# A change to a kernel

A Trainium2 kernel in raw Bass. Each change is traced through the code before it is run; then its result is given, and at the end why.

## The inputs

The reference program's inputs, by name, type and shape:

~~~text
L0_attn_x: float32 [8, 256, 256]
L0_attn_w_qkv: float32 [768, 256]
L0_attn_w_lr: float32 [6, 256]
L0_attn_w_o: float32 [256, 256]
L0_attn_w0: float32 [2, 128, 128]
L0_attn_w1: float32 [2, 128, 128]
L0_attn_w2: float32 [2, 128, 128]
L0_attn_o_norm_w: float32 [128]
L0_ffn_gate_w: float32 [16, 256]
L0_ffn_w13: float32 [16, 352, 256]
L0_ffn_w2: float32 [16, 256, 176]
L0_ffn_sw13: float32 [704, 256]
L0_ffn_sw2: float32 [256, 352]
L0_c: float32 [8, 256]
L0_wmod: float32 [256, 1536]
~~~

## The kernel

This version passes the check below. Parts that the changes do not touch are left out, as marked.

~~~python
import math
import struct
from contextlib import ExitStack
import concourse.bass as bass
from concourse import mybir
F32 = mybir.dt.float32
F32R = mybir.dt.float32r
BF16 = mybir.dt.bfloat16
ALU = mybir.AluOpType
ACT = mybir.ActivationFunctionType
AX = mybir.AxisListType
P = 128
B, L, D = 8, 256, 256
T = B * L
NT = T // P
TPB = L // P
BLK = 512
NBLK = T // BLK
KC = D // P
NH, HD = 2, 128
QKV = 3 * D
NLR = 3 * NH
NMAT = B * NH * 3
MPG = BLK // P
NGRP = NMAT // MPG
E, I, TOPK = 16, 176, 6
IS = 2 * I
ROWS = E * I + IS
CH = -(-ROWS // P)
CPG = 5
NWG = CH // CPG
EARLY = 2
COMBINE_AT = (3, 8)
LAG = 3
SHARED = -(-IS // P)
assert SHARED * P + E * I == CH * P
WCOLS = KC * 2 * P + D
LN_EPS = 1e-5
L2_EPS = 1e-5
BASE_LR = 0.01
BASE_LR_INV = BASE_LR + math.log(-math.expm1(-BASE_LR))
NS_COEFFS = [(4.0848, -6.8946, 2.927), (3.9505, -6.3029, 2.6377), (3.7418, -5.5913, 2.3037),
             (2.8769, -3.1427, 1.2046), (2.8366, -3.0525, 1.2012)]
NS_STEPS = len(NS_COEFFS)
SA, CA, GA, SB_, CB, GB = range(6)
LG0 = BLK // 4
def as_bf16(v):
    bits = struct.unpack("<I", struct.pack("<f", v))[0]
    bits = (bits + 0x7FFF + ((bits >> 16) & 1)) & 0xFFFF0000
    return struct.unpack("<f", struct.pack("<I", bits))[0]
NS = [tuple(as_bf16(v) for v in abc) for abc in NS_COEFFS]
def build(nc, x_d, c_d, wmod_d, qkvw_d, w02_d, w1_d, wnat_d, wo_d, onw_d, gate_d, ident_d, moew_d, comb_d, out_d):
    ctx = ExitStack()
    with ctx:
        def sem(name):
            return ctx.enter_context(nc.semaphore(name))
        top = [(nc.sbuf_base + 63) // 64 * 64]
        def region(nbytes):
            at = top[0]
            top[0] = at + (nbytes + 63) // 64 * 64
            assert top[0] <= nc.sbuf_usable_end, top[0] - nc.sbuf_usable_end
            return at
        def at(name, shape, dt, offset):
            return nc.alloc_sbuf_tensor_at(name, shape, dt, offset=offset)
        def sb(name, shape, dt):
            n = 1
            for s in shape[1:]:
                n *= s
            return at(name, shape, dt, region(n * (2 if dt == BF16 else 4)))
# ... lines 70 to 79 left out
        R_tmp = region(32768)
# ... lines 81 to 89 left out
        X = at("X", [P, NMAT, P], BF16, R_q)
        WT = at("WT", [P, NMAT, P], F32, R_kT)
# ... lines 92 to 99 left out
        def carve(start, names):
            made, where = [], start
            for name, shape, dt in names:
                n = 2 if dt == BF16 else 4
                for s in shape[1:]:
                    n *= s
                made.append(at(name, shape, dt, where))
                where += (n + 31) // 32 * 32
            return made, where
        (wmod, xn, sq, ohot, garow, gaab, gasg, woT, wnat), end = carve(R_tmp, [
            ("wmod", [P, KC, 6 * D], F32), ("xn", [P, 4, D], F32), ("sq", [P, 2, BLK], F32), ("ohot", [B, B, P], F32),
            ("garow", [B, D], F32), ("gaab", [B, D], F32), ("gasg", [B, D], F32), ("woT", [P, NH, D], F32), ("wnat", [P, 6, P], F32)])
        assert end <= R_wo
        (h1hi, h1lo, qkvw, qkvhi), end = carve(R_dw, [
            ("h1hi", [P, 2, KC, L], F32R), ("h1lo", [P, 2, KC, L], F32R),
            ("qkvw", [P, KC, QKV + NLR], F32), ("qkvhi", [P, KC, QKV + NLR], F32R)])
        assert end <= R_tmp
        qkvlo = at("qkvlo", [P, KC, QKV + NLR], F32R, R_dw + 8 * KC * L * 2)
        names = [(f"{n}{i}", [P, 4, P], F32) for i in range(2) for n in ("s_", "hid", "dhb", "dgb", "kl0", "kl2", "vl1")]
        tb, end = carve(R_tmp, names + [("sg", [P, 4, P], F32), ("u", [P, 4, P], F32)])
        assert end <= R_wo
        s_sb, hid, dhb, dgb, kl0, kl2, vl1 = ([tb[i], tb[7 + i]] for i in range(7))
        sg, u = tb[14], tb[15]
        (XT, Ar, Br), end = carve(R_tmp, [
            ("XT", [P, NMAT, P], BF16), ("Ar", [P, 2, BLK], BF16), ("Br", [P, 2, BLK], BF16)])
        assert end <= R_wo
        (g_sb, gh, osq, oT), end = carve(R_tmp, [
            ("g_sb", [P, 2, NH, L], F32), ("gh", [P, 2, NH, L], F32), ("osq", [P, 2, NH, L], F32), ("oT", [P, 2, NH, L], F32)])
        assert end <= R_tmp + 20480
        (ex, pe, top8, rep, msk, cmb), end = carve(R_kT, [
            ("ex", [P, NT, E], F32), ("pe", [P, NT, E + 2], F32), ("top8", [P, NT, 8], F32),
            ("rep", [P, NT, E + 2], F32), ("msk", [P, NT, E], F32), ("cmb", [P, NT, E], F32)])
        assert end <= R_kT + 10240
        (sgm, am, pm), end = carve(R_kT + 10240, [("sgm", [P, 2, BLK], F32), ("am", [P, 2, BLK], F32), ("pm", [P, 3, BLK], F32)])
        assert end <= R_x1T
        (ahi, alo, cw), end = carve(R_tmp, [
            ("ahi", [P, 4, BLK], F32R), ("alo", [P, 3, BLK], F32R), ("cw", [P, 3, BLK], F32)])
        assert end <= R_tmp + 20480
        (raw,), end = carve(R_tmp + 20480, [("raw", [P, 2, WCOLS], F32)])
        assert end <= R_wo
        ident = sb("ident", [P, P], F32)
# ... lines 141 to 172 left out
        fss = sb("fss", [P, NMAT], F32)
# ... lines 174 to 188 left out
        banks = [ctx.enter_context(nc.psum_tensor(f"ps{i}", [P, 2 * BLK], F32)) for i in range(4)]
        def bank(i):
            return banks[i // 2][:, (i % 2) * BLK:(i % 2 + 1) * BLK]
        S = {n: sem(n) for n in (
            "ld_xa", "ld_xb", "ld_xc", "ld_mod", "ld_mod2", "ld_id", "ld_qkv", "ld_c", "ld_wn", "ld_w", "ld_raw0", "ld_raw1", "st_out",
            "const", "silu_c", "mod_ps", "mod_sb", "mod_ok", "ohot_ok", "ga_ps", "ga_sb", "ga_ok", "wo_ok", "gb_ps", "gb_done", "wn_ss", "wn_ok",
            "stat1", "agg1", "var1", "rs_ok", "xn_ok", "tr_ps", "h1_ok", "h1_hi", "h1_lo", "qw_hi", "qw_lo",
            "qkv_ps", "qk_sb", "v_sb", "sq_ok", "ss_ok", "nrm_k", "nrm_q", "nrm_e", "nrm_ok", "sc_k", "sc_q", "at_ps", "at_sb_a", "at_sb_v",
            "lr_z", "lr_e", "lr_c", "lr_ok",
            "up_ps", "sig", "b_sg", "b_u", "b_ds", "b_dhb", "b_hid", "b_t", "b_dg", "b_kl", "b_vl", "dw_ps", "dw_sb",
            "xb_ok", "f_ss",
            "f_ps", "f_sum", "f_norm", "f_b", "f_inv", "x_init", "t0_ps", "t0_a", "t0_v", "t_ps", "t_sb", "a_ps", "a_sb", "b_ps", "b_sb", "x_ps", "x_sb",
            "w_ok", "wt_ps", "wt_sb", "rss_ok", "ws_chain", "w_scale",
            "gh_ps", "g_ok", "gh_ok", "o_ps", "o_ok", "osq_ok", "oss_ps", "oss_v", "rr_ok", "y_ps", "x1a", "x1_ok",
            "x1t_ps", "x1t_ok", "stat2", "agg2", "var2", "rs2_ok", "xn2_ok", "tr2_ps", "h2_ok", "hi_ok", "lo_ok",
            "lg_ps", "rt", "rt_sub", "rt_ex", "cmb_ok", "cmb_ps", "combT_ok", "st_comb", "ld_cw0", "ld_cw1", "ld_cw2",
            "w_hi", "w_prep", "e_up", "e_sg", "e_a", "e_p", "e_hi", "e_lo", "e_dn", "y_acc")}
        block = ctx.enter_context(nc.Block())
        def bc(ap, n):
            return ap.to_broadcast(list(ap.shape[:-1]) + [n])
        def gate_ps(i):
            return up_bank(i)[:, :, 0, :]
        def hid_ps(i):
            return up_bank(i)[:, :, 1, :]
        def up_bank(i):
            return banks[i][:, :].rearrange("p (m g d) -> p m g d", m=4, g=2)
        def dh_ps(i):
            return bank(4 + i).rearrange("p (m d) -> p m d", d=P)
        def xt_ps(m):
            return bank(6 + m % 2).bitcast(BF16)[:, 0:BLK].rearrange("p (a d) -> p a d", d=P)
        FIRST_T = [4, 5, 2, 3, 6, 7, 4, 5, 6, 7, 6, 7]
        def first_xt_ps(g):
            return bank(FIRST_T[g]).bitcast(BF16)[:, 0:BLK].rearrange("p (a d) -> p a d", d=P)
        def frob_ps(b):
            return bank(7)[:, 3 * P:3 * P + 6] if b < B - 2 else bank(3)[:, 0:6]
        NU = NWG * NBLK * CPG
        def unit(n):
            wg, blk, c = n // (NBLK * CPG), n // CPG % NBLK, n % CPG
            return wg, blk, c, slice(blk * BLK, (blk + 1) * BLK)
        def is_shared(n):
            return unit(n)[0] * CPG + unit(n)[2] < SHARED
        routed = [n for n in range(NU) if not is_shared(n)]
        turn = {n: k for k, n in enumerate(routed)}
        pieces = []
# ... lines 233 to 237 left out
        def gate_bank(n):
            return bank((2, 4, 0)[n % 3])
        def lin_bank(n):
            return bank((3, 5, 1)[n % 3])
        def comb_ps(half, i):
            n = COMBINE_AT[half] + 1
            return (gate_bank(n), lin_bank(n))[i][0:E, :]
# ... lines 245 to 254 left out
            def weights(j):
                if j >= 2:
                    sp.wait_ge(S["w_prep"], j - 1)
                sp.dma_start(raw[:, j % 2, :], moew_d[:, j, :]).then_inc(S[f"ld_raw{j % 2}"], 16)
# ... lines 259 to 285 left out
        def _(po):
# ... lines 287 to 290 left out
            def inverse_deviation(blk):
                po.wait_ge(S["var1"], blk + 1)
                po.tensor_tensor(rstd[:, blk * 4:blk * 4 + 4], var2[:, blk * 4:blk * 4 + 4], mhalf[:, :], ALU.pow).then_inc(S["rs_ok"], 1)
            def h1_low(b):
                po.wait_ge(S["h1_hi"], b + 1)
                if b >= 2:
                    po.wait_ge(S["qkv_ps"], TPB * (b - 1))
                po.tensor_tensor(h1lo[:, b % 2, :, :], h1T[:, b % 2, :, :], h1hi[:, b % 2, :, :].bitcast(F32), ALU.subtract).then_inc(S["h1_lo"], 1)
# ... lines 299 to 320 left out
            def frobenius(b):
                m = slice(6 * b, 6 * b + 6)
                po.wait_ge(S["f_sum"], b + 1)
                po.tensor_tensor(fnb[:, m], fsum[:, m], half[:, 0:6], ALU.pow).then_inc(S["f_norm"], 1)
                po.wait_ge(S["f_norm"], b + 1)
                po.tensor_scalar(fnb[:, m], fnb[:, m], 1e-7, None, ALU.add).then_inc(S["f_b"], 1)
            def key_rates(b):
                i, t = b % 2, b * TPB
                if b >= 2:
                    po.wait_ge(S["dw_ps"], b - 1)
                for h in range(NH):
                    for dst, j in ((kl0, 0), (kl2, 2)):
                        out = dst[i][:, :, :].rearrange("p (t h) d -> p t h d", h=NH)[:, :, h, :]
                        po.tensor_tensor(out, qk[:, NH + h, t:t + TPB, :], bc(lr[:, t:t + TPB, 3 * h + j:3 * h + j + 1], P),
                                         ALU.mult).then_inc(S["b_kl"], 1)
            def gate_slope(b):
                po.wait_ge(S["b_u"], b + 1)
                po.tensor_tensor(u[:, :, :], s_sb[b % 2][:, :, :], u[:, :, :], ALU.subtract).then_inc(S["b_ds"], 1)
# ... lines 339 to 349 left out
            def split_weights(j):
                wg, c = divmod(j, CPG)
                if c == 0:
                    if wg == 0:
                        po.wait_ge(S["x_init"], B)
                        po.wait_ge(S["dw_ps"], B)
                    elif wg == 1:
# ... lines 357 to 367 left out
            for g in range(NGRP):
                po.wait_ge(S["x_sb"], NGRP * (NS_STEPS - 1) + g + 1)
                wv = dw[:, g * MPG:(g + 1) * MPG, :]
                po.tensor_tensor(wv, wv, X[:, g * MPG:(g + 1) * MPG, :], ALU.add).then_inc(S["w_ok"], 1)
            def row_scales(b):
                m = slice(6 * b, 6 * b + 6)
                po.wait_ge(S["rss_ok"], 6 * (b + 1))
                po.tensor_tensor(rowsn[:, m], rows[:, m], half[:, 0:6], ALU.pow).then_inc(S["ws_chain"], 1)
                po.wait_ge(S["ws_chain"], 3 * b + 1)
                po.tensor_scalar(rowsi[:, m], rowsn[:, m], L2_EPS, None, ALU.add).then_inc(S["ws_chain"], 1)
                po.wait_ge(S["ws_chain"], 3 * b + 2)
                po.tensor_tensor(rowsn[:, m], rowsi[:, m], mone[:, :], ALU.pow).then_inc(S["ws_chain"], 1)
                po.wait_ge(S["ws_chain"], 3 * b + 3)
                po.tensor_tensor(wsc[:, b, :], rowsn[:, m], wnorm[:, :], ALU.mult).then_inc(S["w_scale"], 1)
# ... lines 382 to 395 left out
        def _(ac):
# ... lines 397 to 403 left out
            def h1_out(b):
                ac.wait_ge(S["tr_ps"], b + 1)
                if b >= 2:
                    ac.wait_ge(S["h1_lo"], b - 1)
                for c in range(KC):
                    ac.activation(h1T[:, b % 2, c, :], bank(b % 2)[:, c * L:(c + 1) * L], ACT.Identity,
                                  scale=modc[:, CA, c, b:b + 1], bias=modc[:, SA, c, b:b + 1]).then_inc(S["h1_ok"], 1)
                ac.wait_ge(S["h1_ok"], KC * (b + 1))
                if b >= 2:
                    ac.wait_ge(S["qkv_ps"], TPB * (b - 1))
                ac.activation(h1hi[:, b % 2, :, :], h1T[:, b % 2, :, :], ACT.Copy).then_inc(S["h1_hi"], 1)
            def turned_out(blk, kind):
                for h in range(NH):
                    n = blk * 6 + kind * NH + h
                    ac.wait_ge(S["at_ps"], n + 1)
                    dst = (vT, kT)[kind]
                    ac.activation(dst[:, h, blk * BLK:(blk + 1) * BLK], bank(2 + n % 2), ACT.Copy).then_inc(S["at_sb_a"], 1)
            def sigmoid(b):
                i = b % 2
                ac.wait_ge(S["up_ps"], b + 1)
                if b >= 2:
                    ac.wait_ge(S["b_ds"], b - 1)
                ac.activation(s_sb[i][:, :, :], gate_ps(i), ACT.Sigmoid, bias=zero[:, :]).then_inc(S["sig"], 1)
# ... lines 427 to 458 left out
            ac.wait_ge(S["lr_ok"], 1)
            def sum_out(b):
                ac.wait_ge(S["f_ps"], b + 1)
                ac.activation(fsum[:, 6 * b:6 * b + 6], frob_ps(b), ACT.Copy).then_inc(S["f_sum"], 1)
            def first_turned(g):
                ac.wait_ge(S["t0_ps"], g + 1)
                ac.activation(XT[:, g * MPG:(g + 1) * MPG, :], first_xt_ps(g), ACT.Copy).then_inc(S["t0_a"], 1)
            def grads_out(b):
                for h in range(NH):
                    m = b * 6 + h * 3
                    if h == 0:
                        ac.wait_ge(S["dw_ps"], b + 1)
                    ac.activation(dw[:, m:m + 3, :], bank(6 + h)[:, 0:3 * P].rearrange("p (a d) -> p a d", d=P),
                                  ACT.Copy).then_inc(S["dw_sb"], 1)
            def grad_squares(b):
                ac.wait_ge(S["xb_ok"], b + 1)
                for m in range(b * 6, b * 6 + 6):
                    if m:
                        ac.wait_ge(S["f_ss"], m)
                    ac.activation(junk[:, :], X[:, m, :], ACT.Square, bias=zero[:, :], accum_out=fss[:, m:m + 1]).then_inc(S["f_ss"], 1)
            for b in range(B):
                i, t = b % 2, b * TPB
# ... lines 481 to 485 left out
                    for h in range(NH):
                        ac.activation(vl1[i][:, tl * NH + h, :], v[:, h, t + tl, :], ACT.Copy,
                                      scale=lr[:, t + tl, 3 * h + 1:3 * h + 2]).then_inc(S["b_vl"], 1)
                if b >= 2:
                    grad_squares(b - 2)
                if b >= 1:
                    grads_out(b - 1)
                if b >= 3:
                    sum_out(b - 3)
            grad_squares(B - 2)
            grads_out(B - 1)
            sum_out(B - 3)
            for g in (0, 2):
                first_turned(g)
            sum_out(B - 2)
            first_turned(4)
            grad_squares(B - 1)
            sum_out(B - 1)
            for g in (6, 8):
                first_turned(g)
            for r in range(NGRP * NS_STEPS + 2):
                n = r
                if n < NGRP * NS_STEPS:
                    ac.wait_ge(S["a_ps"], n + 1)
                    if n >= 2:
                        ac.wait_ge(S["b_sb"], n - 1)
                    ac.activation(Ar[:, n % 2, :], bank(n % 2), ACT.Copy, scale=NS[n // NGRP][1]).then_inc(S["a_sb"], 1)
                if r == 2:
                    first_turned(10)
                n = r - 2
                if n >= 0:
                    g = n % NGRP
                    ac.wait_ge(S["x_ps"], n + 1)
                    ac.activation(X[:, g * MPG:(g + 1) * MPG, :], bank(4 + n % 2).rearrange("p (a d) -> p a d", d=P),
                                  ACT.Copy).then_inc(S["x_sb"], 1)
            def row_squares(b):
                ac.wait_ge(S["w_ok"], (6 * b + 5) // MPG + 1)
                for m in range(6 * b, 6 * b + 6):
                    if m:
                        ac.wait_ge(S["rss_ok"], m)
                    ac.activation(junk[:, :], dw[:, m, :], ACT.Square, bias=zero[:, :], accum_out=rows[:, m:m + 1]).then_inc(S["rss_ok"], 1)
            def exponentials(half):
                tiles = slice(half * (NT // 2), (half + 1) * (NT // 2))
                ac.wait_ge(S["rt_sub"], half + 1)
                ac.activation(ex[:, tiles, :], ex[:, tiles, :], ACT.Exp, bias=zero[:, :]).then_inc(S["rt_ex"], 1)
            def combine_out(half):
                ac.wait_ge(S["cmb_ps"], half + 1)
                for i in range(2):
                    blk = 2 * half + i
                    ac.activation(combT[:, blk * BLK:(blk + 1) * BLK], comb_ps(half, i), ACT.Copy).then_inc(S["combT_ok"], 1)
            def gate_out(b):
                ac.wait_ge(S["gh_ps"], b + 1)
                ac.wait_ge(S["w_scale"], b + 1)
                if b >= 2:
                    ac.wait_ge(S["gh_ok"], NH * (b - 1))
                for h in range(NH):
                    ac.activation(g_sb[:, b % 2, h, :], bank(2)[:, h * L:(h + 1) * L], ACT.Silu,
                                  scale=wsc[:, b, 3 * h:3 * h + 1], bias=zero[:, :]).then_inc(S["g_ok"], 1)
# ... lines 544 to 575 left out
            def high(n):
                ac.wait_ge(S["e_p"], n + 1)
                if n >= 4:
                    ac.wait_ge(S["e_dn"], n - 3)
                ac.activation(ahi[:, n % 4, :], pm[:, n % 3, :], ACT.Copy).then_inc(S["e_hi"], 1)
# ... lines 581 to 593 left out
        def _(pe_):
            mm = pe_.matmul
            def modulation(js):
                for j in js:
                    for c in range(KC):
                        for kc in range(KC):
                            last = mm(bank(3)[:, (j * KC + c) * B:(j * KC + c + 1) * B],
                                      wmod[:, kc, j * D + c * P:j * D + (c + 1) * P], scT[:, kc, :], start=(kc == 0), stop=(kc == KC - 1))
                last.then_inc(S["mod_ps"], 1)
            def xn_turned(b):
                pe_.wait_ge(S["xn_ok"], TPB * (b + 1))
                if b >= 2:
                    pe_.wait_ge(S["h1_ok"], KC * (b - 1))
                for c in range(KC):
                    for tl in range(TPB):
                        last = pe_.transpose(bank(b % 2)[:, c * L + tl * P:c * L + (tl + 1) * P], xn[:, (b * TPB + tl) % 4, c * P:(c + 1) * P], ident[:, :])
                last.then_inc(S["tr_ps"], 1)
            def gate_spread(b):
                pe_.wait_ge(S["ga_ok"], 4)
                pe_.wait_ge(S["ohot_ok"], 1)
                if b < 2:
                    pe_.wait_ge(S["mod_sb"], 3)
                else:
                    pe_.wait_ge(S["gb_done"], b - 1)
                mm(bank(2 + b % 2)[:, 0:D], ohot[:, b, :], garow[:, :], start=True, stop=True).then_inc(S["gb_ps"], 1)
            def turned(blk, kind):
                if kind == 0:
                    pe_.wait_ge(S["v_sb"], 2 * 4 * (blk + 1))
                else:
                    pe_.wait_ge(S["sc_k"] if kind == 1 else S["sc_q"], 4 * (blk + 1))
                for h in range(NH):
                    n = blk * 6 + kind * NH + h
# ... lines 626 to 636 left out
            def fast_up(b):
# ... lines 638 to 646 left out
                else:
                    pe_.wait_ge(S["b_dg"], b - 1)
                for tl in range(TPB):
                    for h in range(NH):
# ... lines 651 to 693 left out
            def grads(b):
                i = b % 2
                pe_.wait_ge(S["b_dg"], b + 1)
                pe_.wait_ge(S["b_kl"], 4 * (b + 1))
                pe_.wait_ge(S["b_vl"], 4 * (b + 1))
                if b >= 1:
                    pe_.wait_ge(S["dw_sb"], NH * b)
                for h in range(NH):
                    for j, (left, right) in enumerate(((dgb, kl0), (vl1, hid), (dhb, kl2))):
                        for tl in range(TPB):
                            last = mm(bank(6 + h)[:, j * P:(j + 1) * P], left[i][:, tl * NH + h, :], right[i][:, tl * NH + h, :],
                                      start=(tl == 0), stop=(tl == TPB - 1))
                last.then_inc(S["dw_ps"], 1)
            def frob_sums(b):
                pe_.wait_ge(S["f_ss"], 6 * (b + 1))
                mm(frob_ps(b), ones[:, :], fss[:, 6 * b:6 * b + 6], start=True, stop=True).then_inc(S["f_ps"], 1)
            def first_turn(g):
                pe_.wait_ge(S["x_init"], (4 * g + 3) // 6 + 1)
                for before in range(g):
                    if FIRST_T[before] == FIRST_T[g]:
                        pe_.wait_ge(S["t0_v" if before % 2 else "t0_a"], before // 2 + 1)
                for a in range(MPG):
                    last = pe_.transpose(first_xt_ps(g)[:, a, :], X[:, g * MPG + a, :], identb[:, :])
                last.then_inc(S["t0_ps"], 1)
            pe_.wait_ge(S["const"], 7 + NS_STEPS)
            for b in range(1, B + 1):
                if b < B:
                    fast_up(b)
                if b >= 3:
                    pe_.wait_ge(S["dw_sb"], NH * (b - 1))
                    if b >= 4:
                        pe_.wait_ge(S["f_sum"], b - 3)
                    frob_sums(b - 3)
                grads(b - 1)
            for g in range(9):
                if g == 4:
                    pe_.wait_ge(S["dw_sb"], NH * B)
                    pe_.wait_ge(S["f_sum"], B - 2)
                    pe_.wait_ge(S["t0_v"], 2)
                    frob_sums(B - 2)
                first_turn(g)
            pe_.wait_ge(S["f_sum"], B - 1)
            frob_sums(B - 1)
            NR = NGRP * NS_STEPS
            for r in range(NR + 4):
                n = r
                if n < NR:
                    g = n % NGRP
                    if n >= NGRP:
                        pe_.wait_ge(S["t_sb"], n + 1 - NGRP)
                    else:
                        pe_.wait_ge(S["t0_v" if n % 2 else "t0_a"], n // 2 + 1)
                    if n >= 2:
                        pe_.wait_ge(S["a_sb"], n - 1)
                    for a in range(MPG):
                        XTm = XT[:, g * MPG + a, :]
                        last = mm(bank(n % 2)[:, a * P:(a + 1) * P], XTm, XTm, start=True, stop=True)
                    last.then_inc(S["a_ps"], 1)
                n = r - 1
                if r in (1, 2, 3):
                    first_turn(8 + r)
                if 0 <= n < NR:
                    pe_.wait_ge(S["a_sb"], n + 1)
                    if n >= 2:
                        pe_.wait_ge(S["b_sb"], n - 1)
                    elif n == 1:
                        pe_.wait_ge(S["f_sum"], B)
                    for a in range(MPG):
                        Am = Ar[:, n % 2, a * P:(a + 1) * P]
                        last = mm(bank(2 + n % 2)[:, a * P:(a + 1) * P], Am, Am, start=True, stop=True)
                    last.then_inc(S["b_ps"], 1)
                n = r - 2
                if 0 <= n < NR:
                    g = n % NGRP
                    pe_.wait_ge(S["b_sb"], n + 1)
                    if n >= 2:
                        pe_.wait_ge(S["x_sb"], n - 1)
                    for a in range(MPG):
                        o = bank(4 + n % 2)[:, a * P:(a + 1) * P]
                        Xm = X[:, g * MPG + a, :]
                        mm(o, aI[:, n // NGRP, :], Xm, start=True, stop=False)
                        last = mm(o, Br[:, n % 2, a * P:(a + 1) * P], Xm, start=False, stop=True)
                    last.then_inc(S["x_ps"], 1)
                n = r - 3
                if 0 <= n < NR - NGRP:
                    g, m = n % NGRP, NGRP + n
                    pe_.wait_ge(S["x_sb"], n + 1)
                    if n >= 2:
                        pe_.wait_ge(S["t_sb"], n - 1)
                    else:
                        pe_.wait_ge(S["t0_v" if n else "t0_a"], 6)
                    for a in range(MPG):
                        last = pe_.transpose(xt_ps(m)[:, a, :], X[:, g * MPG + a, :], identb[:, :])
                    last.then_inc(S["t_ps"], 1)
                n = r - 4
                if n >= NR - NGRP:
                    g = n % NGRP
                    pe_.wait_ge(S["w_ok"], g + 1)
                    if g >= 2:
                        pe_.wait_ge(S["wt_sb"], g - 1)
                    else:
                        pe_.wait_ge(S["t_sb"], NR - NGRP)
                    for a in range(MPG):
                        last = pe_.transpose(bank(6 + g % 2)[:, a * P:(a + 1) * P], dw[:, g * MPG + a, :], ident[:, :])
# ... lines 798 to 800 left out
            def gate_hidden(b):
                if b >= 1:
                    pe_.wait_ge(S["gh_ok"], NH * b)
                for h in range(NH):
                    for o, j in ((bank(2), 0), (bank(3), 2)):
                        last = mm(o[:, h * L:(h + 1) * L], WT[:, b * 6 + 3 * h + j, :], qT[:, h, b * L:(b + 1) * L], start=True, stop=True)
                last.then_inc(S["gh_ps"], 1)
            def outputs(b):
                pe_.wait_ge(S["gh_ok"], NH * (b + 1))
                if b >= 1:
                    pe_.wait_ge(S["o_ok"], NH * b)
                for h in range(NH):
                    last = mm(bank(4)[:, h * L:(h + 1) * L], WT[:, b * 6 + 3 * h + 1, :], gh[:, b % 2, h, :], start=True, stop=True)
                last.then_inc(S["o_ps"], 1)
# ... lines 815 to 898 left out
            def combine_turned(half):
                pe_.wait_ge(S["cmb_ok"], half + 1)
                n = COMBINE_AT[half] + 1
                if n >= 3:
                    pe_.wait_ge(S["e_p"], n - 2)
                for i in range(2):
                    for a in range(4):
                        last = pe_.transpose(comb_ps(half, i)[:, a * P:(a + 1) * P], cmb[:, half * (NT // 2) + 4 * i + a, :], ident[:, :])
                last.then_inc(S["cmb_ps"], 1)
# ... lines 908 to 918 left out
        def _(ve):
# ... lines 920 to 925 left out
            def stats(blk):
                for t in range(blk * 4, blk * 4 + 4):
                    ve.bn_stats(st[:, t, :], x[:, t, :]).then_inc(S["stat1"], 1)
                for t in range(blk * 4, blk * 4 + 4):
                    ve.wait_ge(S["stat1"], t + 1)
                    ve.bn_aggr(mv[:, t, :], st[:, t, :]).then_inc(S["agg1"], 1)
                ve.wait_ge(S["agg1"], 4 * (blk + 1))
                ve.tensor_scalar(var2[:, blk * 4:blk * 4 + 4], mv[:, blk * 4:blk * 4 + 4, 1], LN_EPS, None, ALU.add).then_inc(S["var1"], 1)
            def normalise(b):
                ve.wait_ge(S["rs_ok"], b * TPB // 4 + 1)
                if b >= 2:
                    ve.wait_ge(S["tr_ps"], b - 1)
                for t in range(b * TPB, (b + 1) * TPB):
                    ve.tensor_scalar(xn[:, t % 4, :], x[:, t, :], mv[:, t, 0:1], rstd[:, t:t + 1], ALU.subtract, ALU.mult).then_inc(S["xn_ok"], 1)
            def gate_of(dst, src, mag, sign, done, base):
                ve.scalar_tensor_tensor(out=mag, in0=src, scalar=-1.0, in1=src, op0=ALU.mult, op1=ALU.max).then_inc(done, 1)
                ve.tensor_scalar(sign, src, 0.0, 2.0, ALU.is_ge, ALU.mult).then_inc(done, 1)
                ve.wait_ge(done, base + 2)
                ve.tensor_scalar(mag, mag, 0.25, None, ALU.max).then_inc(done, 1)
                ve.wait_ge(done, base + 3)
                ve.scalar_tensor_tensor(out=dst, in0=sign, scalar=-1.0, in1=mag, op0=ALU.add, op1=ALU.mult).then_inc(done, 1)
            def gate_rows(b):
                ve.wait_ge(S["gb_ps"], b + 1)
                for h in range(NH):
                    last = ve.tensor_tensor(wog[:, b, h, :], bank(2 + b % 2)[:, 0:D], woT[:, h, :], ALU.mult)
                last.then_inc(S["gb_done"], 1)
            def q_out(blk):
                for h in range(NH):
                    n = blk * 6 + 2 * NH + h
                    ve.wait_ge(S["at_ps"], n + 1)
                    ve.tensor_copy(qT[:, h, blk * BLK:(blk + 1) * BLK], bank(2 + n % 2)).then_inc(S["at_sb_v"], 1)
            def scale_k(blk):
                tiles = slice(blk * 4, blk * 4 + 4)
                for i, (part, ready) in enumerate(((slice(NH, 2 * NH), "nrm_k"), (slice(0, NH), "nrm_q"))):
                    n = 2 * blk + i + 1
                    ve.wait_ge(S[ready], blk + 1)
                    ve.tensor_scalar(qkn[:, part, tiles], qkn[:, part, tiles], L2_EPS, None, ALU.add).then_inc(S["nrm_e"], 1)
                    ve.wait_ge(S["nrm_e"], n)
                    ve.reciprocal(rn[:, part, tiles], qkn[:, part, tiles]).then_inc(S["nrm_ok"], 1)
# ... lines 965 to 974 left out
            ve.wait_ge(S["mod_sb"], 1)
            ve.tensor_scalar(modc[:, CA, :, :], modc[:, CA, :, :], 1.0, None, ALU.add).then_inc(S["mod_ok"], 1)
            normalise(0)
            normalise(1)
# ... lines 979 to 984 left out
            for t in range(NT):
# ... lines 986 to 992 left out
                ve.wait_ge(S["sq_ok"], t + 1)
                ve.tensor_reduce(ss[:, :, t], sq[:, t % 2, :].rearrange("p (a d) -> p a d", d=P), AX.X, ALU.add).then_inc(S["ss_ok"], 1)
                if t == 0:
                    ve.wait_ge(S["ld_id"], 16)
# ... lines 997 to 1001 left out
                    ve.wait_ge(S["mod_sb"], 2)
                    ve.tensor_scalar(modc[:, CB, :, :], modc[:, CB, :, :], 1.0, None, ALU.add).then_inc(S["mod_sb"], 1)
                    gate_of(modc[:, GB, :, :], modc[:, GB, :, :], gab[:, :, :], gsg[:, :, :], S["mod_sb"], 3)
                    ve.wait_ge(S["ga_sb"], 1)
# ... lines 1006 to 1023 left out
            def through_gate(b):
                i = b % 2
                ve.wait_ge(S["sig"], b + 1)
                if b >= 2:
                    ve.wait_ge(S["dw_ps"], b - 1)
                if b >= 1:
                    ve.wait_ge(S["b_dg"], b)
                ve.tensor_tensor(sg[:, :, :], s_sb[i][:, :, :], gate_ps(i), ALU.mult).then_inc(S["b_sg"], 1)
                ve.wait_ge(S["b_sg"], b + 1)
                ve.scalar_tensor_tensor(out=u[:, :, :], in0=s_sb[i][:, :, :], scalar=-1.0, in1=sg[:, :, :], op0=ALU.add, op1=ALU.mult).then_inc(S["b_u"], 1)
                ve.tensor_tensor(hid[i][:, :, :], sg[:, :, :], hid_ps(i), ALU.mult).then_inc(S["b_hid"], 1)
                ve.tensor_tensor(dhb[i][:, :, :], sg[:, :, :], dh_ps(i), ALU.mult).then_inc(S["b_dhb"], 1)
            ve.wait_ge(S["v_sb"], 2 * NT)
            ve.tensor_scalar(lrz[:, :, :], lrz[:, :, :], BASE_LR_INV, None, ALU.add).then_inc(S["lr_z"], 1)
            ve.wait_ge(S["lr_z"], 1)
            ve.scalar_tensor_tensor(out=lra[:, :, :], in0=lrz[:, :, :], scalar=-1.0, in1=lrz[:, :, :], op0=ALU.mult, op1=ALU.max).then_inc(S["lr_z"], 1)
# ... lines 1040 to 1044 left out
            def step(ins):
                nonlocal n_c
                n_c += 1
                ins.then_inc(S["lr_c"], 1)
                ve.wait_ge(S["lr_c"], n_c)
# ... lines 1050 to 1057 left out
            step(ve.tensor_scalar(lrz[:, :, :], lrz[:, :, :], 0.0, None, ALU.max))
            ve.scalar_tensor_tensor(out=lr[:, :, :], in0=lrp[:, :, :], scalar=2.0, in1=lrz[:, :, :], op0=ALU.mult, op1=ALU.add).then_inc(S["lr_ok"], 1)
            def cast_grads(b):
                ve.wait_ge(S["dw_sb"], NH * (b + 1))
                ve.tensor_copy(X[:, b * 6:b * 6 + 6, :], dw[:, b * 6:b * 6 + 6, :]).then_inc(S["xb_ok"], 1)
            def x_init(b):
                m = slice(6 * b, 6 * b + 6)
                ve.wait_ge(S["f_b"], b + 1)
                ve.reciprocal(finv[:, m], fnb[:, m]).then_inc(S["f_inv"], 1)
                ve.wait_ge(S["f_inv"], b + 1)
                ve.tensor_tensor(X[:, m, :], X[:, m, :], bc(finv[:, m].rearrange("p (a o) -> p a o", o=1), P), ALU.mult).then_inc(S["x_init"], 1)
            def first_turned(g):
                ve.wait_ge(S["t0_ps"], g + 1)
                ve.tensor_copy(XT[:, g * MPG:(g + 1) * MPG, :], first_xt_ps(g)).then_inc(S["t0_v"], 1)
            for b in range(B):
                i = b % 2
                if b >= 1:
                    through_gate(b)
                ve.wait_ge(S["b_ds"], b + 1)
                ve.tensor_tensor(dgb[i][:, :, :], u[:, :, :], hid_ps(i), ALU.mult).then_inc(S["b_t"], 1)
                ve.wait_ge(S["b_t"], b + 1)
                ve.tensor_tensor(dgb[i][:, :, :], dgb[i][:, :, :], dh_ps(i), ALU.mult).then_inc(S["b_dg"], 1)
                if b >= 1:
                    cast_grads(b - 1)
                if b >= 5:
                    x_init(b - 5)
            x_init(B - 5)
            cast_grads(B - 1)
            first_turned(1)
            first_turned(3)
            x_init(B - 4)
            x_init(B - 3)
            x_init(B - 2)
            first_turned(5)
            first_turned(7)
            x_init(B - 1)
            NR = NGRP * NS_STEPS
            for r in range(NR + 5):
                if r in (1, 3):
                    first_turned(8 + r)
                n = r - 1
                if 0 <= n < NR:
                    ve.wait_ge(S["b_ps"], n + 1)
                    if n >= 2:
                        ve.wait_ge(S["x_ps"], n - 1)
                    _, b_, c_ = NS[n // NGRP]
                    ve.scalar_tensor_tensor(out=Br[:, n % 2, :], in0=bank(2 + n % 2), scalar=c_ / (b_ * b_), in1=Ar[:, n % 2, :],
                                            op0=ALU.mult, op1=ALU.add).then_inc(S["b_sb"], 1)
                n = r - 3
                if 0 <= n < NR - NGRP:
                    g, m = n % NGRP, NGRP + n
                    ve.wait_ge(S["t_ps"], n + 1)
                    ve.tensor_copy(XT[:, g * MPG:(g + 1) * MPG, :], xt_ps(m)).then_inc(S["t_sb"], 1)
                n = r - 5
                if n >= NR - NGRP:
# ... lines 1113 to 1116 left out
            def rstep(ins):
                nonlocal n_r
                n_r += 1
                ins.then_inc(S["rt"], 1)
                ve.wait_ge(S["rt"], n_r)
            def col(ap, tiles):
                return bc(ap[:, tiles].rearrange("p (t o) -> p t o", o=1), E)
            def route_scores(half):
                tiles = slice(half * (NT // 2), (half + 1) * (NT // 2))
                lg = bank(7)[:, LG0:LG0 + NT * E].rearrange("p (t e) -> p t e", e=E)[:, tiles, :]
                ve.wait_ge(S["lg_ps"], (half + 1) * (B // 2))
                rstep(ve.tensor_reduce(mx[:, tiles], lg, AX.X, ALU.max))
                ve.tensor_tensor(ex[:, tiles, :], lg, col(mx, tiles), ALU.subtract).then_inc(S["rt_sub"], 1)
            def route_probs(half):
                tiles = slice(half * (NT // 2), (half + 1) * (NT // 2))
                ve.wait_ge(S["rt_ex"], half + 1)
                rstep(ve.tensor_reduce(sm[:, tiles], ex[:, tiles, :], AX.X, ALU.add))
                rstep(ve.reciprocal(sm[:, tiles], sm[:, tiles]))
                ve.memset(pe[:, tiles, E:E + 2], -1.0)
                rstep(ve.tensor_tensor(pe[:, tiles, 0:E], ex[:, tiles, :], col(sm, tiles), ALU.mult))
            def route_top(half):
                tiles = slice(half * (NT // 2), (half + 1) * (NT // 2))
                for t in range(tiles.start, tiles.stop):
                    ins = ve.max(top8[:, t, :], pe[:, t, 0:E])
                rstep(ins)
                rstep(ve.memset(top8[:, tiles, TOPK:8], -1.0))
                for t in range(tiles.start, tiles.stop):
                    ins = ve.match_replace(rep[:, t, :], top8[:, t, :], pe[:, t, :], -1.0)
                rstep(ins)
                rstep(ve.tensor_scalar(msk[:, tiles, :], rep[:, tiles, 0:E], -1.0, None, ALU.is_equal))
            def route_combine(half):
                tiles = slice(half * (NT // 2), (half + 1) * (NT // 2))
                rstep(ve.tensor_tensor(cmb[:, tiles, :], pe[:, tiles, 0:E], msk[:, tiles, :], ALU.mult))
                rstep(ve.tensor_reduce(sm[:, tiles], cmb[:, tiles, :], AX.X, ALU.add))
                rstep(ve.tensor_scalar(sm[:, tiles], sm[:, tiles], 1e-20, None, ALU.add))
                rstep(ve.reciprocal(mx[:, tiles], sm[:, tiles]))
                ve.tensor_tensor(cmb[:, tiles, :], cmb[:, tiles, :], col(mx, tiles), ALU.mult).then_inc(S["cmb_ok"], 1)
            def low_part(b):
                tok = slice(b * L, (b + 1) * L)
                ve.wait_ge(S["hi_ok"], b + 1)
                ve.tensor_tensor(h2lo[:, :, tok], h2T[:, :, tok], h2hi[:, :, tok].bitcast(F32), ALU.subtract).then_inc(S["lo_ok"], 1)
            def gate_hidden(b):
                ve.wait_ge(S["w_scale"], b + 1)
                if b >= 2:
                    ve.wait_ge(S["o_ps"], b - 1)
                for h in range(NH):
                    ve.wait_ge(S["g_ok"], NH * b + h + 1)
                    ve.scalar_tensor_tensor(out=gh[:, b % 2, h, :], in0=bank(3)[:, h * L:(h + 1) * L], scalar=wsc[:, b, 3 * h + 2:3 * h + 3],
                                            in1=g_sb[:, b % 2, h, :], op0=ALU.mult, op1=ALU.mult).then_inc(S["gh_ok"], 1)
            gate_hidden(0)
            for s in range(B + 1):
# ... lines 1168 to 1185 left out
                if b < B:
                    cols = slice(4 * b, 4 * b + 4)
                    ve.wait_ge(S["oss_ps"], b + 1)
                    if s == B - 2:
                        route_scores(0)
                    ve.tensor_scalar(oss[:, cols], bank(7)[:, cols], 1.0 / HD, LN_EPS, ALU.mult, ALU.add).then_inc(S["oss_v"], 1)
                if s + 1 < B:
                    gate_hidden(s + 1)
                if s >= 2:
                    low_part(s - 2)
                if b < B:
                    ve.wait_ge(S["rr_ok"], b + 1)
                    tiles = range(b * TPB, (b + 1) * TPB)
                    for h, done in enumerate(("x1a", "x1_ok")):
                        for t in tiles:
                            ve.wait_ge(S["y_ps"] if h == 0 else S["x1a"], t + 1)
                            ve.scalar_tensor_tensor(out=x[:, t, :], in0=bank(5 * (t % TPB))[:, h * D:(h + 1) * D], scalar=rr[:, t * NH + h:t * NH + h + 1],
                                                    in1=x[:, t, :], op0=ALU.mult, op1=ALU.add).then_inc(S[done], 1)
                    for t in tiles:
                        ve.wait_ge(S["x1_ok"], t + 1)
# ... lines 1206 to 1209 left out
                    ve.wait_ge(S["agg2"], TPB * (b + 1))
                    ve.tensor_scalar(var2[:, b * TPB:(b + 1) * TPB], mv[:, b * TPB:(b + 1) * TPB, 1], LN_EPS, None, ALU.add).then_inc(S["var2"], 1)
            def low(n):
                ve.wait_ge(S["e_hi"], n + 1)
                if n >= 3:
                    ve.wait_ge(S["e_dn"], n - 2)
                ve.tensor_tensor(alo[:, n % 3, :], pm[:, n % 3, :], ahi[:, n % 4, :].bitcast(F32), ALU.subtract).then_inc(S["e_lo"], 1)
            def add_y(q):
                blk = q % NBLK
                ve.wait_ge(S["e_dn"], (q + 1) * CPG)
                for c in range(KC):
                    for i in range(BLK // L):
                        b = blk * (BLK // L) + i
                        y = x1T[:, c, b * L:(b + 1) * L]
                        ve.scalar_tensor_tensor(out=y, in0=bank(6 + c)[:, i * L:(i + 1) * L], scalar=modc[:, GB, c, b:b + 1], in1=y,
                                                op0=ALU.mult, op1=ALU.add).then_inc(S["y_acc"], 1)
            ve.wait_ge(S["x1t_ok"], B)
            for n in range(NU + LAG):
# ... lines 1228 to 1259 left out
def kernel(**inputs):
# ... lines 1261 to 1264 left out
    def parts(m, n):
        return np.ascontiguousarray(m.reshape(n, m.shape[0] // n, *m.shape[1:]).swapaxes(0, 1))
# ... lines 1267 to 1292 left out
    args = [nc.dram_tensor(f"in_{k}", v.shape, mybir.dt.from_np(v.dtype), kind="ExternalInput").ap() for k, v in arrays.items()]
    out = nc.dram_tensor("out_0", (P, KC, T), F32, kind="ExternalOutput").ap()
    comb = nc.dram_tensor("combine", (E, T), F32).ap()
# ... lines 1296 to 1300 left out
~~~

## The check

Each version is built for the chip and then run in the instruction-level simulator with its race detector on. The run must end, and the outputs must be finite and agree with the reference within bounds. A version can fail by a data race, a semaphore race, a deadlock, NaN or inf, wrong values, a read of memory that it has not written, or a refusal by the build. The simulator fills memory that was never written with NaN and refuses most reads of bytes that still belong to an earlier tile.

## Change 1, to the kernel above

~~~diff
--- before.py
+++ after.py
@@ -120,6 +120,7 @@
         assert end <= R_wo
         s_sb, hid, dhb, dgb, kl0, kl2, vl1 = ([tb[i], tb[7 + i]] for i in range(7))
         sg, u = tb[14], tb[15]
+        gsq = at("gsq", [P, 6, P], F32, R_tmp + 14 * 2048)
         (XT, Ar, Br), end = carve(R_tmp, [
             ("XT", [P, NMAT, P], BF16), ("Ar", [P, 2, BLK], BF16), ("Br", [P, 2, BLK], BF16)])
         assert end <= R_wo
@@ -196,7 +197,7 @@
             "qkv_ps", "qk_sb", "v_sb", "sq_ok", "ss_ok", "nrm_k", "nrm_q", "nrm_e", "nrm_ok", "sc_k", "sc_q", "at_ps", "at_sb_a", "at_sb_v",
             "lr_z", "lr_e", "lr_c", "lr_ok",
             "up_ps", "sig", "b_sg", "b_u", "b_ds", "b_dhb", "b_hid", "b_t", "b_dg", "b_kl", "b_vl", "dw_ps", "dw_sb",
-            "xb_ok", "f_ss",
+            "xb_ok", "f_ss", "g_sq", "f_s7",
             "f_ps", "f_sum", "f_norm", "f_b", "f_inv", "x_init", "t0_ps", "t0_a", "t0_v", "t_ps", "t_sb", "a_ps", "a_sb", "b_ps", "b_sb", "x_ps", "x_sb",
             "w_ok", "wt_ps", "wt_sb", "rss_ok", "ws_chain", "w_scale",
             "gh_ps", "g_ok", "gh_ok", "o_ps", "o_ok", "osq_ok", "oss_ps", "oss_v", "rr_ok", "y_ps", "x1a", "x1_ok",
@@ -216,11 +217,12 @@
             return bank(4 + i).rearrange("p (m d) -> p m d", d=P)
         def xt_ps(m):
             return bank(6 + m % 2).bitcast(BF16)[:, 0:BLK].rearrange("p (a d) -> p a d", d=P)
-        FIRST_T = [4, 5, 2, 3, 6, 7, 4, 5, 6, 7, 6, 7]
+        FIRST_T = [4, 5, 2, 3, 4, 5, 6, 7, 6, 7, 6, 7]
+        TURN_AT = {0: 6, 1: 7, 2: 8, 5: 9, 8: 10, 9: 11}
         def first_xt_ps(g):
             return bank(FIRST_T[g]).bitcast(BF16)[:, 0:BLK].rearrange("p (a d) -> p a d", d=P)
         def frob_ps(b):
-            return bank(7)[:, 3 * P:3 * P + 6] if b < B - 2 else bank(3)[:, 0:6]
+            return bank(1)[:, 0:6] if b == B - 2 else bank(7)[:, 3 * P:3 * P + 6]
         NU = NWG * NBLK * CPG
         def unit(n):
             wg, blk, c = n // (NBLK * CPG), n // CPG % NBLK, n % CPG
@@ -492,17 +494,13 @@
                     grads_out(b - 1)
                 if b >= 3:
                     sum_out(b - 3)
-            grad_squares(B - 2)
-            grads_out(B - 1)
             sum_out(B - 3)
             for g in (0, 2):
                 first_turned(g)
+            grad_squares(B - 2)
+            grads_out(B - 1)
             sum_out(B - 2)
             first_turned(4)
-            grad_squares(B - 1)
-            sum_out(B - 1)
-            for g in (6, 8):
-                first_turned(g)
             for r in range(NGRP * NS_STEPS + 2):
                 n = r
                 if n < NGRP * NS_STEPS:
@@ -510,8 +508,10 @@
                     if n >= 2:
                         ac.wait_ge(S["b_sb"], n - 1)
                     ac.activation(Ar[:, n % 2, :], bank(n % 2), ACT.Copy, scale=NS[n // NGRP][1]).then_inc(S["a_sb"], 1)
-                if r == 2:
-                    first_turned(10)
+                if TURN_AT.get(r - 1, 1) % 2 == 0:
+                    first_turned(TURN_AT[r - 1])
+                if r == 3:
+                    sum_out(B - 1)
                 n = r - 2
                 if n >= 0:
                     g = n % NGRP
@@ -705,13 +705,20 @@
                                       start=(tl == 0), stop=(tl == TPB - 1))
                 last.then_inc(S["dw_ps"], 1)
             def frob_sums(b):
-                pe_.wait_ge(S["f_ss"], 6 * (b + 1))
+                if b < B - 1:
+                    pe_.wait_ge(S["f_ss"], 6 * (b + 1))
+                else:
+                    pe_.wait_ge(S["f_s7"], 1)
                 mm(frob_ps(b), ones[:, :], fss[:, 6 * b:6 * b + 6], start=True, stop=True).then_inc(S["f_ps"], 1)
             def first_turn(g):
                 pe_.wait_ge(S["x_init"], (4 * g + 3) // 6 + 1)
                 for before in range(g):
                     if FIRST_T[before] == FIRST_T[g]:
                         pe_.wait_ge(S["t0_v" if before % 2 else "t0_a"], before // 2 + 1)
+                if g == 6:
+                    pe_.wait_ge(S["dw_sb"], NH * B)
+                elif g >= 9:
+                    pe_.wait_ge(S["t_sb"], {9: 2, 10: 5, 11: 6}[g])
                 for a in range(MPG):
                     last = pe_.transpose(first_xt_ps(g)[:, a, :], X[:, g * MPG + a, :], identb[:, :])
                 last.then_inc(S["t0_ps"], 1)
@@ -724,16 +731,15 @@
                     if b >= 4:
                         pe_.wait_ge(S["f_sum"], b - 3)
                     frob_sums(b - 3)
+                if b == B:
+                    pe_.wait_ge(S["b_dg"], B)
+                    for g in range(3):
+                        first_turn(g)
+                    pe_.wait_ge(S["f_sum"], B - 2)
                 grads(b - 1)
-            for g in range(9):
-                if g == 4:
-                    pe_.wait_ge(S["dw_sb"], NH * B)
-                    pe_.wait_ge(S["f_sum"], B - 2)
-                    pe_.wait_ge(S["t0_v"], 2)
-                    frob_sums(B - 2)
+            frob_sums(B - 2)
+            for g in range(3, 6):
                 first_turn(g)
-            pe_.wait_ge(S["f_sum"], B - 1)
-            frob_sums(B - 1)
             NR = NGRP * NS_STEPS
             for r in range(NR + 4):
                 n = r
@@ -745,19 +751,19 @@
                         pe_.wait_ge(S["t0_v" if n % 2 else "t0_a"], n // 2 + 1)
                     if n >= 2:
                         pe_.wait_ge(S["a_sb"], n - 1)
+                    elif n == 1:
+                        pe_.wait_ge(S["f_sum"], B - 1)
                     for a in range(MPG):
                         XTm = XT[:, g * MPG + a, :]
                         last = mm(bank(n % 2)[:, a * P:(a + 1) * P], XTm, XTm, start=True, stop=True)
                     last.then_inc(S["a_ps"], 1)
                 n = r - 1
-                if r in (1, 2, 3):
-                    first_turn(8 + r)
                 if 0 <= n < NR:
                     pe_.wait_ge(S["a_sb"], n + 1)
                     if n >= 2:
                         pe_.wait_ge(S["b_sb"], n - 1)
-                    elif n == 1:
-                        pe_.wait_ge(S["f_sum"], B)
+                    else:
+                        pe_.wait_ge(S["t0_v" if n else "t0_a"], 2)
                     for a in range(MPG):
                         Am = Ar[:, n % 2, a * P:(a + 1) * P]
                         last = mm(bank(2 + n % 2)[:, a * P:(a + 1) * P], Am, Am, start=True, stop=True)
@@ -768,6 +774,8 @@
                     pe_.wait_ge(S["b_sb"], n + 1)
                     if n >= 2:
                         pe_.wait_ge(S["x_sb"], n - 1)
+                    else:
+                        pe_.wait_ge(S["t0_v" if n else "t0_a"], 3)
                     for a in range(MPG):
                         o = bank(4 + n % 2)[:, a * P:(a + 1) * P]
                         Xm = X[:, g * MPG + a, :]
@@ -780,11 +788,20 @@
                     pe_.wait_ge(S["x_sb"], n + 1)
                     if n >= 2:
                         pe_.wait_ge(S["t_sb"], n - 1)
-                    else:
-                        pe_.wait_ge(S["t0_v" if n else "t0_a"], 6)
+                    if n in (0, 6):
+                        pe_.wait_ge(S["t0_a"], 5 if n == 0 else 6)
+                    elif n in (1, 3, 7):
+                        if n == 1:
+                            pe_.wait_ge(S["f_sum"], B)
+                        pe_.wait_ge(S["t0_v"], {1: 4, 3: 5, 7: 6}[n])
                     for a in range(MPG):
                         last = pe_.transpose(xt_ps(m)[:, a, :], X[:, g * MPG + a, :], identb[:, :])
                     last.then_inc(S["t_ps"], 1)
+                if r in TURN_AT:
+                    first_turn(TURN_AT[r])
+                if r == 2:
+                    pe_.wait_ge(S["t0_v"], 4)
+                    frob_sums(B - 1)
                 n = r - 4
                 if n >= NR - NGRP:
                     g = n % NGRP
@@ -1081,20 +1098,23 @@
                     cast_grads(b - 1)
                 if b >= 5:
                     x_init(b - 5)
+            first_turned(1)
             x_init(B - 5)
-            cast_grads(B - 1)
-            first_turned(1)
-            first_turned(3)
             x_init(B - 4)
             x_init(B - 3)
-            x_init(B - 2)
+            first_turned(3)
+            cast_grads(B - 1)
+            ve.wait_ge(S["xb_ok"], B)
+            ve.tensor_tensor(gsq[:, :, :], X[:, 6 * (B - 1):, :], X[:, 6 * (B - 1):, :], ALU.mult).then_inc(S["g_sq"], 1)
+            ve.wait_ge(S["g_sq"], 1)
+            ve.tensor_reduce(fss[:, 6 * (B - 1):], gsq[:, :, :], AX.X, ALU.add).then_inc(S["f_s7"], 1)
             first_turned(5)
-            first_turned(7)
-            x_init(B - 1)
             NR = NGRP * NS_STEPS
             for r in range(NR + 5):
-                if r in (1, 3):
-                    first_turned(8 + r)
+                if r in (3, 6):
+                    x_init(B - 2 if r == 3 else B - 1)
+                if TURN_AT.get(r - 1, 0) % 2:
+                    first_turned(TURN_AT[r - 1])
                 n = r - 1
                 if 0 <= n < NR:
                     ve.wait_ge(S["b_ps"], n + 1)
~~~

### Trace

1. Hunks, in order.
 - New `gsq` [P,6,P] F32 at R_tmp+28672, 3072 bytes per partition, over `sg` and half of `u`.
 - New semaphores `g_sq`, `f_s7`.
 - `FIRST_T` moves groups 4..8 to banks 4,5,6,7,6; `TURN_AT` spreads groups 6..11 over rounds 0,1,2,5,8,9; `frob_ps(6)` goes to bank 1, `frob_ps(7)` to bank 7 columns 384..389.
 - Scalar: tail reordered, `grad_squares(7)` gone, first turns and `sum_out(7)` moved into the rounds.
 - Tensor: `frob_sums` waits on `f_s7` for b=7; `first_turn` gains waits for g=6 and g>=9; groups 0..2 go before `grads(7)`; new waits for A n=1, B n<2, X n<2, transposes n in (0,1,3,6,7); `frob_sums(7)` at r=2.
 - Vector: tail reordered, squares of batch 7 in `gsq`, `x_init(6)` at r=3, `x_init(7)` at r=6.

2. Constants: B=8, NGRP=12, NR=60. `first_turn` issues in order 0,1,2 | 3,4,5 | 6 (r0), 7 (r1), 8 (r2), 9 (r5), 10 (r8), 11 (r9), so `t0_ps` = g+1 names the right group. Scalar tests `TURN_AT.get(r - 1, 1) % 2 == 0`: groups 6 at r=1, 8 at r=3, 10 at r=9. `t0_a` thus counts 0,2,4,6,8,10 as 1..6. Vector tests odd: 7 at r=2, 9 at r=6, 11 at r=10, and `t0_v` counts 1,3,5,7,9,11 as 1..6. The defaults 1 and 0 trigger nothing.

3. Groups 0..2 before `grads(7)`: are banks 4, 5 and 2 free? Batch 7 (i=1) reads `hid_ps(1)` in banks 2/3 and `dh_ps(1)` in bank 5; the last read carries `b_dg` 8. `pe_.wait_ge(S["b_dg"], B)` precedes the turns, and the sigmoid's read is ordered through `sig`. Yes, free. `x_init` needs are 1, 2, 2; Vector has done three by its trip b=7.

4. Does XT, written earlier now, hit live scratch? XT spans R_tmp 0..12288: the i=0 buffers s_, hid, dhb, dgb, kl0, kl2. Ar spans 12288..14336 (vl1[0]); Br 14336..16384 (s_[1]). `grads(7)` reads hid[1] from 16384 upward. The i=0 buffers other than s_[0] were last read by `grads(6)`, earlier on the tensor queue, whose matmuls the Trainium skill (TensorE page) says start and complete in program order; `t0_ps` comes after it. The readers of s_[0] and s_[1] finish before `b_dg` 8 through `b_ds`. No overlap with live data.

5. Bank 7 around `grads(7)`: `frob_sums(5)` writes columns 384..389 and Scalar reads them in `sum_out(5)`, now ahead of `grads_out(7)`. The Trainium skill (PSUM page) says a matmul write and another engine's read of one bank and quadrant collide even at different columns. `pe_.wait_ge(S["f_sum"], B - 2)` is 6, met by `sum_out(5)`, and stands before `grads(b - 1)`. Closed by that wait.

6. Could that wait hang? `sum_out(5)` follows Scalar's trip b=7: `grad_squares(5)`, `grads_out(6)` (dw_ps 7, issued), `sum_out(4)`. `f_ps` 6 is already issued. Nothing there needs `grads(7)`. Then Scalar takes groups 0 and 2, `grad_squares(6)` (xb_ok 7, from Vector's trip 7), `grads_out(7)`, `sum_out(6)`, group 4. It proceeds.

7. `frob_sums(6)` in bank 1: the last reader of up_bank(0) is batch 6, under `b_dg` 7. A n=1 writes bank 1 after `f_sum` 7, which is `sum_out(6)`. A n=0 uses bank 0. Clear.

8. Groups 3..5: bank 3 is free by `b_dg` 8. Group 4 reuses bank 4 after `t0_a` 1, group 5 bank 5 after `t0_v` 1; `x_init` 3, 4, 4. Vector runs group 1, `x_init(3..5)`, then group 3. `x_init(5)` needs `f_sum` 6, already met in step 6; group 3 needs `t0_ps` 4, which waits for `f_ss` 42 from Scalar alone. No cycle. `cast_grads(7)` then takes `dw_sb` 16.

9. The new Vector squares: X matrices 42..47 are written by `cast_grads(7)`, and `ve.wait_ge(S["xb_ok"], B)` waits for all eight. gsq [P,6,128] is written, `g_sq` awaited, then reduced to fss[:, 42:48], six columns. `sg` and `u` were last read by Vector before `b_dg` 8, and the pool engine's in-place `u` was awaited through `b_ds` 8. The region ends at 31744, inside R_tmp's 32768; `raw` is 20480..26624. Both inputs are in the same partitions, all fp32 or bf16 in SBUF: legal. fss columns 42..47 now have only this writer, and `f_s7` 1 guards the matmul. Values are sums of squares of the same bf16 X.

10. Rounds 0..2. r=0: A n=0 after `t0_a` 1; turn 6 in bank 6 after `dw_sb` 16 and `x_init` 5. r=1: A n=1; B n=0 into bank 2 after `t0_a` 2 (group 2 copied); turn 7 in bank 7, `x_init` 6, with `dw_sb` 16 and `f_sum` 6 passed earlier on this queue. r=2: B n=1 into bank 3 after `t0_v` 2; X n=0 into bank 4 after `t0_a` 3; turn 8 in bank 6 after `t0_a` 4, made by Scalar at r=1 from `t0_ps` 7. Then `t0_v` 4 (Vector r=2, ahead of its Br n=1) and `frob_sums(7)`. Group 7's copy is complete before bank 7 is written.

11. r=3: X n=1 into bank 5 after `t0_v` 3. Transpose n=0, m=12, bank 6, after `t0_a` 5: Scalar r=3 does Ar n=3 (a_ps 4 issued, b_sb 2 from Vector r=2), then group 8, then `sum_out(7)`. No need of Vector r=3. r=4: transpose n=1, bank 7, after `f_sum` 8 and `t0_v` 4. Vector r=3 `x_init(6)` needs only `f_sum` 7 through the pool engine.

12. r=5: turn 9 in bank 7. Bank 7's newest transpose is n=1, copied at `t_sb` 2: matches {9: 2}. `x_init` 7 comes from Vector r=3. r=6: transpose n=3 waits `t0_v` 5; Vector r=6 does `x_init(7)` (f_sum 8 met at Scalar r=3), then group 9, `t0_ps` 10 from r=5. r=8: turn 10, bank 6, newest there n=4, `t_sb` 5: matches, from Vector r=7. r=9: transpose n=6 waits `t0_a` 6, Scalar r=9, which needs a_ps 10, b_sb 8 and `t0_ps` 11 from r=8; turn 11 in bank 7 after n=5, `t_sb` 6: matches. r=10: transpose n=7 waits `t0_v` 6, taken by Vector r=10 before Br n=9. A n=11 at r=11 reads group 11 after `t0_v` 6.

13. Does `x_init(7)` in place race with the iteration? It touches groups 10 and 11; X n=10 runs at r=12, after turn 10 demanded `x_init` 8. `x_init(6)` touches matrices 36..41; turn 9 demands 7. Later trips (n=30, n=59) use the unchanged n-1 and n+1-NGRP waits.

14. The removed Scalar `grad_squares(7)` leaves `f_ss` ending at 42; the only later wait on 48 is replaced by `f_s7`. Pool-engine code that waits for `x_init` B comes after gsq's last use on Vector. The placement of its `frobenius` calls, and the aliases in the omitted allocation lines, are left out.

15. Forecast: no fault found. The riskiest access is bank 7, shared by group 7, `frob_ps(7)`, the step transposes and group 9; `t0_v` 4 before `frob_sums(7)`, `f_sum` 8 before transpose n=1, and `t_sb` 2 before turn 9 close it. The run is expected to end with correct values.

Verdict before the run: it passes the check (chance of passing: 88 in 100).

### Result

The version passed the check. It also gave the right result on a Trainium2 chip.

## Why change 1 passed

A near version failed with a data race:

~~~text
PsumBankConflict: PSUM bank conflict (core 0): PE WRITE(ps3) and the earlier Activation READ(ps3) both use PSUM bank 7, partitions 0-31, and nothing orders them: the earlier instruction is Activation instruction #199 and engine PE is only synchronized with Activation instructions through #198.
Prior Instruction I-1214 : ACT Activation wait:S[f_ps]>=6 out=[dt.float32@fsum_151_set+30:[[48, 128], [1, 6]]] in=[dt.float32@ps3_set+896:[[1024, 128], [1, 6]], 0, 1, 0] func=ActivationFunctionType.Copy  update:S[f_sum]++1
[cut]
~~~

From that version to this one:

~~~diff
--- before.py
+++ after.py
@@ -736,6 +736,6 @@
                     for g in range(3):
                         first_turn(g)
+                    pe_.wait_ge(S["f_sum"], B - 2)
                 grads(b - 1)
-            pe_.wait_ge(S["f_sum"], B - 2)
             frob_sums(B - 2)
             for g in range(3, 6):
~~~

Bank 7 around `grads(7)` is where the change could most easily have broken. `frob_sums(5)` writes columns 384 to 389 of bank 7 and Scalar reads them in `sum_out(5)`, while `grads(7)` writes columns 0 to 383 of the same bank. Before the change Scalar ran `grads_out(B - 1)` first, which waits for `dw_ps` 8, so that read came after `grads(7)` had finished. The change moves `sum_out(B - 3)` ahead of it and loses that order.

The new `pe_.wait_ge(S["f_sum"], B - 2)` before `grads(b - 1)` replaces it: `f_sum` 6 is the increment of `sum_out(5)`. The near version has the same wait after `grads(b - 1)`. Its message names both sides: Activation `I-1214`, waiting for `f_ps` 6 and writing `fsum` from column 30 (batch 5), reads `ps3` at 896, which is 512 + 384 in bank 7. The other side is a PE write to bank 7, by the differing line likely the first such matmul of `grads(7)`.

The deciding rule is in the message and on the Trainium skill's PSUM page: two engines may not use one bank and quadrant at once, even at different columns. The wait cannot hang, since `sum_out(5)` needs nothing from `grads(7)`. The near version on a chip: not run; the page says such a collision raises an error.

The trace in hindsight. The forecast was right. Step 5 decided it: it named `sum_out(5)` moved ahead of `grads_out(7)`, the shared bank at different columns, and the wait that closes it; step 6 showed that the wait ends. Step 1 is false in one place: "`FIRST_T` moves groups 4..8 to banks 4,5,6,7,6". Only groups 4 to 7 move; group 8 was in bank 6 before and stays there. Nothing later rests on it. Step 14 left open the placement of the `frobenius` calls and the omitted allocation lines; the pass settles both for the checked run.

To carry over. When a read of PSUM is moved ahead of a step that used to hold it back, look for every other engine's access to the same bank and quadrant, reads and other columns included, and check that it is ordered against that read, as here by a wait on that read before the write.
